# A change to a kernel

A Trainium2 kernel in Tile. Each change is traced through the code before it is run; then its result is given, and at the end why.

## The inputs

The reference program's inputs, by name, type and shape:

~~~text
L0_attn_a_x: float32 [8, 512, 128]
L0_attn_a_time_maa_x: float32 [128]
L0_attn_a_time_maa_w: float32 [128]
L0_attn_a_time_maa_k: float32 [128]
L0_attn_a_time_maa_v: float32 [128]
L0_attn_a_time_maa_r: float32 [128]
L0_attn_a_time_maa_g: float32 [128]
L0_attn_a_time_maa_w1: float32 [128, 160]
L0_attn_a_time_maa_w2: float32 [5, 32, 128]
L0_attn_a_time_decay: float32 [128]
L0_attn_a_time_decay_w1: float32 [128, 64]
L0_attn_a_time_decay_w2: float32 [64, 128]
L0_attn_a_time_faaaa: float32 [16, 8]
L0_attn_a_W_r: float32 [128, 128]
L0_attn_a_W_k: float32 [128, 128]
L0_attn_a_W_v: float32 [128, 128]
L0_attn_a_W_g: float32 [128, 128]
L0_attn_a_W_o: float32 [128, 128]
L0_attn_a_ln_gamma: float32 [128]
L0_attn_a_ln_beta: float32 [128]
L0_attn_b_Wq: float32 [128, 128]
L0_attn_b_Wk: float32 [128, 128]
L0_attn_b_Wv: float32 [128, 128]
L0_attn_b_Wo: float32 [128, 128]
L0_attn_b_Wqp: float32 [128, 128]
L0_attn_b_Wkp: float32 [128, 128]
L0_attn_b_lambda_raw: float32 [16]
L0_ffn_router_w: float32 [8, 128]
L0_ffn_w1: float32 [8, 256, 128]
L0_ffn_w2: float32 [8, 128, 256]
~~~

## The kernel

This version passes the check below.

~~~python
import math
from contextlib import ExitStack
import concourse.bass as bass
import concourse.tile as tile
from concourse import mybir
from concourse._compat import with_exitstack
FP = mybir.dt.float32
FR = mybir.dt.float32r
BF = mybir.dt.bfloat16
U32 = mybir.dt.uint32
AF = mybir.ActivationFunctionType
ALU = mybir.AluOpType
AX = mybir.AxisListType
PSUM = bass.MemoryType.PSUM
B, T, C = 8, 512, 128
H, K = 16, 8
NT = T // 128
E, F = 8, 256
LN_EPS = 1e-5
GN_EPS = 1e-5 * 8**2
AMP_EPS = 1e-6
SCALE = 1.0 / math.sqrt(K)
PI = 3.1415925
MASKED = -1e30
LOWEST = -3e38
ROUND = 2.0**23
TRIG, LOGS, GELU = "silu_and_others", "natural_log_exp_and_others", "gelu_and_others"
PAIR = 2
TILES = PAIR * T * 2 // 128 + E - 1
COLS = dict(ident=128, tie=64, mean=128, iota=TILES + 1, which=2, reset=E * PAIR * NT)
MIX_COLS = dict(sel=64, block=128, center=128, pmean=128)
BF_COLS = dict(mask=T, before=128, ones=128)
def columns(table):
    at, n = {}, 0
    for name, w in table.items():
        at[name] = slice(n, n + w)
        n += w
    return at, n
@with_exitstack
def hybrid_layer_kernel(
    ctx: ExitStack,
    tc: tile.TileContext,
    x: bass.AP,
    vecs: bass.AP,
    maa_w1: bass.AP,
    maa_w2: bass.AP,
    dec_w1: bass.AP,
    dec_w2: bass.AP,
    w_rkvgo: bass.AP,
    w_attn: bass.AP,
    w_ao: bass.AP,
    router: bass.AP,
    experts: bass.AP,
    consts: bass.AP,
    mix_consts: bass.AP,
    bf_consts: bass.AP,
    out: bass.AP,
    qk_dram: bass.AP,
    mv_dram: bass.AP,
    av_dram: bass.AP,
    xs0_dram: bass.AP,
    xs1_dram: bass.AP,
    ys0_dram: bass.AP,
    ys1_dram: bass.AP,
):
    nc = tc.nc
    xs_dram, ys_dram = (xs0_dram, xs1_dram), (ys0_dram, ys1_dram)
    V, G, A, PE, SP = nc.vector, nc.gpsimd, nc.scalar, nc.tensor, nc.sync
    cp = ctx.enter_context(tc.tile_pool(name="const", bufs=1))
    me = ctx.enter_context(tc.tile_pool(name="moe", bufs=1))
    at = ctx.enter_context(tc.tile_pool(name="feat", bufs=1))
    pe_ = ctx.enter_context(tc.tile_pool(name="pe", bufs=1, space=PSUM))
    pm_ = ctx.enter_context(tc.tile_pool(name="pm", bufs=2, space=PSUM))
    def const(name, shape, src=None, dtype=FP, eng=None, pool=None):
        t = (pool or cp).tile(shape, dtype, tag=name, name=name)
        if src is not None:
            (eng or SP).dma_start(t, src)
        return t
    def bank(name, pool=None, tag="e"):
        return (pool or pe_).tile([128, T], FP, tag=tag, name=name)
    xb = [cp.tile([128, NT, C], FP, tag=f"x{b}", name=f"x{b}") for b in range(B)]
    def load_x(b):
        SP.dma_start(xb[b], x[b].rearrange("(t p) c -> p t c", p=128))
    load_x(0)
    cols, n_cols = columns(COLS)
    cst = const("cst", [128, n_cols], consts, eng=A)
    ident, head_mean = cst[:, cols["ident"]], cst[:, cols["mean"]]
    vec = const("vec", [128, 11], vecs, eng=A)
    maa_x, maa_f, decay, u = vec[:, 0:1], vec[:, 1:6], vec[:, 6:7], vec[:, 7:8]
    gamma, beta, lam_c = vec[:, 8:9], vec[:, 9:10], vec[:, 10:11]
    rwt = const("rwt", [128, E], router)
    wv = const("wv", [128, C], w_attn[:, 4 * C : 5 * C])
    wao = const("wao", [128, C], w_ao)
    bcols, n_bcols = columns(BF_COLS)
    in_bf = const("in_bf", [128, n_bcols], dtype=BF)
    def filled(name, shape, value):
        t = const(name, shape)
        G.memset(t, value)
        return t
    neg_half = filled("neg_half", [128, NT], -0.5)
    euler = filled("euler", [128, PAIR * NT], math.e)
    ones = filled("ones", [128, 1], 1.0)
    amp_eps = filled("amp_eps", [128, 1], AMP_EPS)
    gn_eps = filled("gn_eps", [128, 1], GN_EPS)
    wah = const("wah", [128, 4 * C], dtype=FR)
    wal = const("wal", [128, 4 * C], dtype=FR)
    with tc.tile_pool(name="parts", bufs=1) as pp:
        wa = const("wa", [128, 4 * C], w_attn[:, 0 : 4 * C], pool=pp)
        V.tensor_copy(wah, wa)
        V.tensor_tensor(wal, wa, wah.bitcast(FP), ALU.subtract)
        fb = const("fb", [128, n_bcols], bf_consts, pool=pp)
        V.tensor_copy(in_bf, fb)
        zero = const("zero", [128, C], pool=pp)
        G.memset(zero, 0.0)
        for i in range(2):
            SP.dma_start(
                xs_dram[i].rearrange("(j p) c -> p j c", p=128), zero.unsqueeze(1).to_broadcast([128, TILES, C])
            )
    visit = dict(table=None, load=None, acts=[])
    def follows(ins, before):
        tc.add_manual_dep(
            ins, before.name,
            mybir.DependencyInfo(mybir.DependencyClass.NoSync, mybir.DependencyReason.DATA),
            reason="activation tables",
        )
    def act(table, *args, **kw):
        if table != visit["table"]:
            load = A.preload_act_table_set(table).ins
            for ins in [visit["load"]] * (visit["load"] is not None) + visit["acts"]:
                follows(load, ins)
            visit.update(table=table, load=load, acts=[])
        ins = A.activation(*args, **kw).ins
        follows(ins, visit["load"])
        visit["acts"].append(ins)
    act(GELU, lam_c, lam_c, AF.Tanh)
    G.tensor_scalar(lam_c, lam_c, -0.25, None, ALU.mult)
    G.tensor_scalar(gamma, gamma, -0.25, None, ALU.mult)
    G.tensor_scalar(beta, beta, 0.5, None, ALU.mult)
    def normalized(b, pool, tag="xn", bufs=1):
        def tile_(name, shape, bufs=1):
            return pool.tile([128, NT, *shape], FP, tag=tag + name, name=tag + name, bufs=bufs)
        st, mv, rs, xn = tile_("st", [6]), tile_("mv", [2]), tile_("rs", []), tile_("", [C], bufs)
        for t in range(NT):
            V.bn_stats(st[:, t, :], xb[b][:, t, :])
        for t in range(NT):
            V.bn_aggr(mv[:, t, :], st[:, t, :])
        G.tensor_scalar(rs, mv[:, :, 1], LN_EPS, None, ALU.add)
        G.tensor_tensor(rs, rs, neg_half, ALU.pow)
        for t in range(NT):
            V.tensor_scalar(
                xn[:, t, :], xb[b][:, t, :], mv[:, t, 0:1], rs[:, t : t + 1], ALU.subtract, ALU.mult
            )
        return xn
    def transposed(xn, p):
        for t in range(NT):
            PE.transpose(p[:, t * 128 : (t + 1) * 128], xn[:, t, :], ident)
        return p
    def product(p, wh, wl, xh, xl):
        PE.matmul(p, wh, xh, start=True, stop=False)
        PE.matmul(p, wh, xl, start=False, stop=False)
        PE.matmul(p, wl, xh, start=False, stop=True)
    def run(*lists):
        n = max(map(len, lists), default=0)
        done = [0] * len(lists)
        for i in range(n):
            for k, steps in enumerate(lists):
                while done[k] * n < (i + 1) * len(steps):
                    steps[done[k]]()
                    done[k] += 1
    def last_of_pool():
        return next(
            i for i in reversed(nc.cur_bb.bb.instructions)
            if i.engine == mybir.EngineType.Pool and "Tensor" in type(i).__name__
        )
    group_of = [0]
    def small(name, shape, dtype=FP, bufs=1):
        return me.tile([128, *shape], dtype, tag=f"{name}{len(shape)}", name=name, bufs=bufs)
    def selected(lg, TT):
        other = lg.unsqueeze(2).to_broadcast([128, TT, E, E])
        own = lg.unsqueeze(3).to_broadcast([128, TT, E, E])
        front = small("front", [PAIR * NT, E, E], BF)[:, 0:TT]
        level = small("level", [PAIR * NT, E, E], BF)[:, 0:TT]
        V.tensor_tensor(level, other, own, ALU.is_equal)
        V.tensor_tensor(front, other, own, ALU.is_gt)
        flat = level.rearrange("p t e f -> p t (e f)")
        G.tensor_tensor(flat, flat, cst[:, cols["tie"]].unsqueeze(1).to_broadcast([128, TT, E * E]), ALU.mult)
        G.tensor_tensor(front, front, level, ALU.add)
        ahead = small("ahead", [PAIR * NT, E])[:, 0:TT]
        V.tensor_reduce(ahead, front, AX.X, ALU.add)
        sel = small("sel", [2, PAIR * NT, E])[:, :, 0:TT]
        V.tensor_tensor(
            sel, ahead.unsqueeze(1).to_broadcast([128, 2, TT, E]),
            cst[:, cols["which"]].unsqueeze(2).unsqueeze(3).to_broadcast([128, 2, TT, E]), ALU.is_equal,
        )
        return sel
    def weights(lg, sel, TT):
        own = small("own", [2, PAIR * NT, E])[:, :, 0:TT]
        V.tensor_tensor(own, sel, lg.unsqueeze(1).to_broadcast([128, 2, TT, E]), ALU.mult)
        g = small("gate", [2, PAIR * NT], bufs=3)[:, :, 0:TT]
        V.tensor_reduce(g, own, AX.X, ALU.add)
        d = small("d", [PAIR * NT])[:, 0:TT]
        V.tensor_tensor(d, g[:, 1], g[:, 0], ALU.subtract)
        G.tensor_tensor(d, euler[:, 0:TT], d, ALU.pow)
        V.tensor_scalar(g[:, 0], d, 1.0, None, ALU.add)
        V.reciprocal(g[:, 0], g[:, 0])
        V.tensor_tensor(g[:, 1], d, g[:, 0], ALU.mult)
        return g
    def moe(bs, last):
        turn = group_of[0] % 2
        group_of[0] += 1
        xs, ys = xs_dram[turn], ys_dram[turn]
        TT = NT * len(bs)
        n_tiles = TT * 2 + E - 1
        w = {"xn": []}
        lg = small("lg", [PAIR * NT, E], bufs=2)[:, 0:TT]
        def norm(k):
            xn = normalized(bs[k], me, "xg", 2)
            w["xn"].append(xn)
            xnt = me.tile([128, T], FP, tag="xgt", name="xgt")
            A.copy(xnt, transposed(xn, bank("pt")))
            pl = bank("pl")
            for t in range(NT):
                PE.matmul(
                    pl[:, t * E : (t + 1) * E], xnt[:, t * 128 : (t + 1) * 128], rwt, start=True, stop=True
                )
            V.tensor_copy(lg[:, k * NT : (k + 1) * NT], pl[:, : NT * E].rearrange("p (t e) -> p t e", e=E))
        def rank():
            w["sel"] = sel = selected(lg, TT)
            w["m"] = m = small("m", [E, PAIR * NT], BF)[:, :, 0:TT]
            V.tensor_tensor(m.rearrange("p e t -> p t e"), sel[:, 0], sel[:, 1], ALU.add)
        def place():
            sel, m = w["sel"], w["m"]
            p = bank("pp")
            before, total = (
                p[:, i * E * TT : (i + 1) * E * TT].rearrange("p (e t) -> p e t", e=E) for i in range(2)
            )
            PE.matmul(before, in_bf[:, bcols["before"]], m, start=True, stop=True)
            PE.matmul(total, in_bf[:, bcols["ones"]], m, start=True, stop=True)
            sums = small("sums", [E, PAIR * NT])[:, :, 0:TT]
            reset = cst[:, cols["reset"]].rearrange("p (e t) -> p e t", e=E)[:, :, 0:TT]
            V.tensor_copy(sums, total)
            incl = small("incl", [E, PAIR * NT])[:, :, 0:TT]
            for e in range(E):
                V.tensor_tensor_scan(incl[:, e, :], reset[:, e, :], sums[:, e, :], 0.0, ALU.mult, ALU.add)
            ends = small("ends", [3, E])
            V.tensor_scalar(ends[:, 0], incl[:, :, TT - 1], 1.0 / 128, 63.5 / 128, ALU.mult, ALU.add)
            V.tensor_scalar(ends[:, 0], ends[:, 0], ROUND, ROUND, ALU.add, ALU.subtract)
            V.tensor_tensor_scan(
                ends[:, 1], ones.to_broadcast([128, E]), ends[:, 0], 0.0, ALU.mult, ALU.add
            )
            V.tensor_tensor(ends[:, 2], ends[:, 1], ends[:, 0], ALU.subtract)
            V.tensor_tensor(incl, incl, sums, ALU.subtract)
            V.scalar_tensor_tensor(
                incl, ends[:, 2].unsqueeze(2).to_broadcast([128, E, TT]), 128.0, incl, ALU.mult, ALU.add
            )
            V.tensor_tensor(incl, incl, before, ALU.add)
            own = small("own", [2, PAIR * NT, E])[:, :, 0:TT]
            slot = incl.rearrange("p e t -> p t e").unsqueeze(1).to_broadcast([128, 2, TT, E])
            V.tensor_tensor(own, sel, slot, ALU.mult)
            at_ = small("at", [2, PAIR * NT])[:, :, 0:TT]
            V.tensor_reduce(at_, own, AX.X, ALU.add)
            w["slot"] = slots = small("slots", [2, PAIR * NT], U32, bufs=3)[:, :, 0:TT]
            V.tensor_copy(slots, at_)
            of = small("of", [TILES, E])[0:1, 0:n_tiles]
            V.tensor_tensor(
                of, ends[0:1, 1].unsqueeze(1).to_broadcast([1, n_tiles, E]),
                cst[0:1, cols["iota"]][:, 0:n_tiles].unsqueeze(2).to_broadcast([1, n_tiles, E]), ALU.is_le,
            )
            tile_of = small("tile_of", [TILES])[0:1, 0:n_tiles]
            V.tensor_reduce(tile_of, of, AX.X, ALU.add)
            w["expert"] = expert = small("expert", [TILES], U32, bufs=3)[0:1, 0:n_tiles]
            V.tensor_scalar(expert, tile_of, E - 1.0, None, ALU.min)
        def weigh():
            w["gate"] = weights(lg, w["sel"], TT)
        def scatter(k, t, i):
            q = k * NT + t
            with tc.issue_after(last_of_pool()):
                ins = G.indirect_dma_start(
                    xs, bass.IndirectOffsetOnAxis(ap=w["slot"][:, i, q : q + 1], axis=0), w["xn"][k][:, t, :], None,
                    bounds_check=n_tiles * 128 - 1,
                ).ins
            key = f"slots of {bs[0]} {last}"
            tc.declare_no_dep(ins, group=key, reason="other slots")
            tc.add_to_no_dep_group(key, ins)
        def fetch(p):
            js = range(2 * p, min(2 * p + 2, n_tiles))
            if p % 2 == 0:
                n = min(4, n_tiles - 2 * p)
                xt = me.tile([128, 4, C], FP, tag="xs", name="xs", bufs=2)
                SP.dma_start(xt[:, 0:n], xs[256 * p : 256 * p + 128 * n].rearrange("(j p) c -> p j c", p=128))
                w["xt", p // 2] = xt, n
            w["wt", p] = []
            for j in js:
                e = SP.value_load(w["expert"][0:1, j : j + 1], min_val=0, max_val=E - 1)
                wt_ = me.tile([128, 2 * F], FP, tag="wt", name="wt", bufs=6)
                SP.dma_start(wt_, experts[bass.ds(e * 128, 128), :])
                w["wt", p].append(wt_)
        def up(p):
            if p % 2 == 0:
                xt, n = w["xt", p // 2]
                px = bank("px", pm_)
                for j in range(n):
                    PE.transpose(px[:, j * 128 : (j + 1) * 128], xt[:, j, :], ident)
                w["xT"] = me.tile([128, 4 * C], FP, tag="xT", name="xT", bufs=2)
                A.copy(w["xT"][:, 0 : n * 128], px[:, 0 : n * 128])
            ws = w["wt", p]
            ph = bank("ph", pm_)
            for j in range(len(ws)):
                s = (2 * (p % 2) + j) * 128
                for i in range(2):
                    r = (2 * j + i) * 128
                    PE.matmul(
                        ph[:, r : r + 128], ws[j][:, i * 128 : (i + 1) * 128], w["xT"][:, s : s + 128],
                        start=True, stop=True,
                    )
            w["h", p] = h = me.tile([128, T], FP, tag="h", name="h", bufs=3)
            act(GELU, h[:, 0 : len(ws) * 256], ph[:, 0 : len(ws) * 256], AF.Gelu)
        def down(p):
            h, ws = w.pop(("h", p)), w.pop(("wt", p))
            py = bank("py", pm_)
            n = len(ws)
            for j in range(n):
                for i in range(2):
                    r = (2 * j + i) * 128
                    PE.matmul(
                        py[:, j * 128 : (j + 1) * 128], h[:, r : r + 128], ws[j][:, F + i * 128 : F + (i + 1) * 128],
                        start=(i == 0), stop=(i == 1),
                    )
            yb = me.tile([128, 2, C], FP, tag="yb", name="yb", bufs=4)
            A.copy(yb[:, 0:n].rearrange("p j c -> p (j c)"), py[:, 0 : n * 128])
            SP.dma_start(ys[256 * p : 256 * p + 128 * n].rearrange("(j p) c -> p j c", p=128), yb[:, 0:n])
        def collect(k, t, i):
            b, q = bs[k], k * NT + t
            yg = me.tile([128, C], FP, tag="yg", name="yg", bufs=6)
            with tc.issue_after(last_of_pool()):
                G.indirect_dma_start(
                    yg, None, ys, bass.IndirectOffsetOnAxis(ap=w["slot"][:, i, q : q + 1], axis=0),
                    bounds_check=n_tiles * 128 - 1,
                )
            V.scalar_tensor_tensor(
                xb[b][:, t, :], yg, w["gate"][:, i, q : q + 1], xb[b][:, t, :], ALU.mult, ALU.add
            )
            if last and t == NT - 1 and i == 1:
                SP.dma_start(out[b].rearrange("(t p) c -> p t c", p=128), xb[b])
        n_pairs = -(-n_tiles // 2)
        ks = range(len(bs))
        sort = [lambda k=k: norm(k) for k in ks] + [rank, place, weigh]
        each = [(k, t, i) for k in ks for t in range(NT) for i in range(2)]
        scatters = [lambda a=a: scatter(*a) for a in each]
        def tiles(lo, hi):
            lo, hi = (min(3 * i, n_pairs) for i in (lo, hi))
            def step(p):
                if p == lo:
                    fetch(p)
                if p < hi:
                    up(p)
                if p > lo:
                    down(p - 1)
                if p + 1 < hi:
                    fetch(p + 1)
            return [lambda p=p: step(p) for p in range(lo, hi + 1)]
        return sort, scatters, tiles, [lambda a=a: collect(*a) for a in each]
    def dense(b):
        w = {}
        TT = NT
        def norm():
            xn = normalized(b, me, "xg", 2)
            w["xT"] = me.tile([128, T], FP, tag="xgt", name="xgt")
            A.copy(w["xT"], transposed(xn, bank("pt")))
        def gates():
            xnt = w["xT"]
            pl = bank("pl")
            for t in range(NT):
                PE.matmul(
                    pl[:, t * E : (t + 1) * E], xnt[:, t * 128 : (t + 1) * 128], rwt, start=True, stop=True
                )
            lg = small("lg", [PAIR * NT, E], bufs=2)[:, 0:TT]
            V.tensor_copy(lg, pl[:, : NT * E].rearrange("p (t e) -> p t e", e=E))
            sel = selected(lg, TT)
            g = weights(lg, sel, TT)
            w["gate"] = gate = small("all_gates", [NT, E])
            own = small("own", [2, PAIR * NT, E])[:, :, 0:TT]
            V.tensor_tensor(own, sel, g.unsqueeze(3).to_broadcast([128, 2, TT, E]), ALU.mult)
            V.tensor_tensor(gate, own[:, 0], own[:, 1], ALU.add)
        def fetch(e):
            w["wt", e] = wt_ = me.tile([128, 2 * F], FP, tag="wt", name="wt", bufs=6)
            SP.dma_start(wt_, experts[e * 128 : (e + 1) * 128, :])
        def up(e):
            for i in range(2):
                ph = bank("ph", pm_)
                PE.matmul(ph, w["wt", e][:, i * 128 : (i + 1) * 128], w["xT"], start=True, stop=True)
                w["h", e, i] = h = me.tile([128, T], FP, tag="h", name="h", bufs=3)
                act(GELU, h, ph, AF.Gelu)
        def down(e):
            py = bank("py")
            for t in range(NT):
                s = slice(t * 128, (t + 1) * 128)
                for i in range(2):
                    PE.matmul(
                        py[:, s], w["h", e, i][:, s], w["wt", e][:, F + i * 128 : F + (i + 1) * 128],
                        start=(i == 0), stop=(i == 1),
                    )
            for t in range(NT):
                V.scalar_tensor_tensor(
                    xb[b][:, t, :], py[:, t * 128 : (t + 1) * 128], w["gate"][:, t, e : e + 1], xb[b][:, t, :],
                    ALU.mult, ALU.add,
                )
                if e == E - 1:
                    SP.dma_start(out[b, t * 128 : (t + 1) * 128], xb[b][:, t, :])
        def step(e):
            if e < E:
                fetch(e)
                up(e)
            if e > 0:
                down(e - 1)
        return [norm, gates] + [lambda e=e: step(e) for e in range(E + 1)]
    class Group:
        def __init__(self, bs, last):
            self.sort, self.scatters, self.tiles, self.collects = moe(bs, last)
    def features(b):
        w = {}
        def norm():
            xn = normalized(b, at)
            p = transposed(xn, bank("pt"))
            w["xnt"] = xnt = at.tile([128, T], FP, tag="xnt", name="xnt")
            A.copy(xnt, p)
            w["xh"] = at.tile([128, T], FR, tag="xh", name="xh")
            A.copy(w["xh"], p)
            w["xl"] = at.tile([128, T], FR, tag="xl", name="xl")
            V.tensor_tensor(w["xl"], xnt, w["xh"].bitcast(FP), ALU.subtract)
        def projected(i):
            p = bank("pj")
            s = slice(i * C, (i + 1) * C)
            product(p, wah[:, s], wal[:, s], w["xh"], w["xl"])
            return p
        def wide(tag):
            return at.tile([128, 2, T], FP, tag=tag, name=tag)
        def part(f, full, times=1.0):
            hi = at.tile([128, 2, T], FR, tag="hi", name="hi")
            G.tensor_scalar(hi, full, times, 1.0, ALU.mult, ALU.mult)
            lo = at.tile([128, 2, T], FR, tag="lo", name="lo")
            V.scalar_tensor_tensor(lo, full, times, hi.bitcast(FP), ALU.mult, ALU.subtract)
            for i, src in enumerate((hi, lo)):
                r = 24 * i + 8 * f
                for side in range(2):
                    SP.dma_start(
                        qk_dram[b, side, r : r + 8].rearrange("d h t -> h d t"), src[:, side, :].bitcast(FP)
                    )
        def raws():
            w["raw"], w["y"] = wide("t1"), wide("t2")
            for i in range(2):
                p = projected(i)
                A.copy(w["raw"][:, i, :], p)
                A.activation(w["y"][:, i, :], p, AF.Abs)
            part(0, w["raw"])
        def values():
            p = bank("pv")
            for t in range(NT):
                s = slice(t * 128, (t + 1) * 128)
                PE.matmul(p[:, s], w["xnt"][:, s], wv, start=True, stop=True)
            v = at.tile([128, T], FP, tag="v", name="v")
            A.copy(v, p)
            SP.dma_start(av_dram[b], v.rearrange("p (t c) -> p t c", c=C))
        def softplus():
            raw, y = w["raw"], w["y"]
            act(LOGS, y, y, AF.Exp, scale=-1.0)
            w["amp"], w["d"] = amp, d = wide("t3"), wide("t4")
            act(LOGS, amp, y, AF.Ln, bias=ones)
            V.tensor_scalar(d, y, 1.0, 1.0, ALU.add, ALU.subtract)
            G.tensor_tensor(d, y, d, ALU.subtract)
            V.scalar_tensor_tensor(d, raw, 0.0, d, ALU.max, ALU.add)
            V.tensor_tensor(amp, amp, d, ALU.add)
            A.activation(y, amp, AF.Square)
            w["m"] = wide("t1")
            for i in range(2):
                p = bank("pq")
                PE.matmul(p, head_mean, y[:, i, :], start=True, stop=True)
                A.activation(w["m"][:, i, :], p, AF.Identity, bias=amp_eps)
        def normed():
            y, amp, d = w["y"], w["amp"], w["d"]
            act(LOGS, y, w["m"], AF.Ln)
            act(LOGS, y, y, AF.Exp, scale=-0.5)
            A.activation(d, y, AF.Square)
            V.tensor_tensor(d, w["m"], d, ALU.mult)
            V.scalar_tensor_tensor(y, d, 3.0, y, ALU.subtract, ALU.mult)
            for i, c in enumerate((lam_c, neg_half[:, 0:1])):
                V.scalar_tensor_tensor(amp[:, i, :], amp[:, i, :], c, y[:, i, :], ALU.mult, ALU.mult)
        def tanhs():
            w["th"] = wide("t1")
            for i in range(2):
                act(GELU, w["th"][:, i, :], projected(2 + i), AF.Tanh)
        def phases():
            th, sn, amp = w["th"], wide("t4"), w["amp"]
            act(TRIG, sn, th, AF.Sin, scale=PI)
            act(TRIG, th, th, AF.Sin, scale=PI / 2)
            V.tensor_tensor(sn, sn, amp, ALU.mult)
            part(2, sn)
            A.activation(th, th, AF.Square)
            V.scalar_tensor_tensor(th, th, 0.5, amp, ALU.subtract, ALU.mult)
            part(1, th, -2.0)
        return [norm, raws, values], [softplus, normed], [tanhs], [phases]
    firsts = [Group((2 * g, 2 * g + 1), False) for g in range(B // 2)]
    seconds = [Group(bs, True) for bs in ((0, 1), (2, 3), (4, 5), (6,))]
    none = ([], [], [], [])
    taken = [
        (firsts[0], 3, {3: (0, 4), 4: (4, 16)}, {4: (0, 2), 5: (2, 4)}, {6: (0, 8), 7: (8, 16)}),
        (firsts[1], 5, {5: (0, 4), 6: (4, 16)}, {6: (0, 2), 7: (2, 4)}, {8: (0, 16)}),
        (firsts[2], 7, {7: (0, 4), 8: (4, 16)}, {8: (0, 2), 10: (2, 4)}, {10: (0, 8), 11: (8, 16)}),
        (firsts[3], 9, {9: (0, 4), 10: (4, 16)}, {12: (0, 2), 14: (2, 4)}, {14: (0, 8), 15: (8, 16)}),
        (seconds[0], 13, {13: (0, 6), 14: (6, 16)}, {16: (0, 2), 18: (2, 4)}, {18: (0, 6), 19: (6, 12), 20: (12, 16)}),
        (seconds[1], 17, {17: (0, 6), 18: (6, 16)}, {20: (0, 2), 22: (2, 4)}, {22: (0, 6), 23: (6, 12), 24: (12, 16)}),
        (seconds[2], 21, {21: (0, 6), 22: (6, 16)}, {24: (0, 4)}, {24: (0, 16)}),
        (seconds[3], 23, {24: (0, 8)}, {}, {}),
    ]
    def beside(turn):
        sort, scatters, tiles_, collects = [], [], [], []
        for group, sorted_, scattered, tiled, collected in taken:
            if turn in collected:
                lo, hi = collected[turn]
                collects += group.collects[lo:hi]
            if turn == sorted_:
                sort += group.sort
            if turn in scattered:
                lo, hi = scattered[turn]
                scatters += group.scatters[lo:hi]
            if turn in tiled:
                tiles_ += group.tiles(*tiled[turn])
        return sort, scatters, tiles_, collects
    with (
        tc.tile_pool(name="rwc", bufs=1) as rc,
        tc.tile_pool(name="rw1", bufs=1) as rw,
        tc.tile_pool(name="rw2", bufs=2) as rw2,
        tc.tile_pool(name="pmm", bufs=3, space=PSUM) as mm,
        tc.tile_pool(name="prc", bufs=1, space=PSUM) as pr,
        tc.tile_pool(name="pyt", bufs=1, space=PSUM) as py,
    ):
        mcols, n_mcols = columns(MIX_COLS)
        mst = const("mst", [128, n_mcols], mix_consts, eng=A, pool=rc)
        sel_j = mst[:, mcols["sel"]].rearrange("p (a m) -> p a m", a=2)
        block, center, pmean = (mst[:, mcols[n]] for n in ("block", "center", "pmean"))
        mw1 = const("mw1", [128, 160], maa_w1, eng=A, pool=rc)
        mw2a = const("mw2a", [128, C], maa_w2[0:128, :], eng=A, pool=rc)
        mw2b = const("mw2b", [32, C], maa_w2[128:160, :], eng=A, pool=rc)
        dw1 = const("dw1", [128, 64], dec_w1, eng=A, pool=rc)
        dw2 = const("dw2", [64, C], dec_w2, eng=A, pool=rc)
        wt = const("wt", [128, 5, C], w_rkvgo, eng=A, pool=rc)
        w_r, w_k, w_v, w_g, w_o = (wt[:, i, :] for i in range(5))
        for b in range(1, B):
            load_x(b)
        kept = {}
        def mix_inputs(b):
            w = {}
            def mbank(name):
                return bank(name, mm, "mm")
            def norm():
                xn = normalized(b, rw)
                xnt = rw2.tile([128, T + 1], FP, tag="xnt", name="xnt")
                G.memset(xnt[:, 0:1], 0.0)
                A.copy(xnt[:, 1 : T + 1], transposed(xn, mbank("pt")))
                w["xn"] = xnt[:, 1 : T + 1]
                w["xx"] = xx = rw.tile([128, T], FP, tag="xx", name="xx")
                G.tensor_tensor(xx, xnt[:, 0:T], w["xn"], ALU.subtract)
                w["xm"] = rw.tile([128, T], FP, tag="xm", name="xm")
                V.scalar_tensor_tensor(w["xm"], xx, maa_x, w["xn"], ALU.mult, ALU.add)
            def tanhs():
                pa = mbank("pa")
                PE.matmul(pa, mw1[:, 0:128], w["xm"], start=True, stop=True)
                w["ma"] = rw.tile([128, T], FP, tag="ma", name="ma")
                act(GELU, w["ma"], pa, AF.Tanh)
                pb = mbank("pb")
                PE.matmul(pb[0:32, :], mw1[:, 128:160], w["xm"], start=True, stop=True)
                w["mb"] = rw.tile([32, T], FP, tag="mb", name="mb")
                act(GELU, w["mb"], pb[0:32, :], AF.Tanh)
            def mixed(f):
                pf = mbank("pf")
                if f < 4:
                    s = slice(32 * f, 32 * f + 32)
                    PE.matmul(pf, mw2a[s, :], w["ma"][s, :], start=True, stop=True)
                else:
                    PE.matmul(pf, mw2b, w["mb"], start=True, stop=True)
                xf = rw.tile([128, T], FP, tag="xf", name="xf", bufs=3)
                V.scalar_tensor_tensor(xf, pf, maa_f[:, f : f + 1], w["xx"], ALU.add, ALU.mult)
                G.tensor_tensor(xf, xf, w["xn"], ALU.add)
                w[f] = xf
            def projected(f, weight):
                p = mbank("p")
                PE.matmul(p, weight, w[f], start=True, stop=True)
                return p
            def decays():
                pd = mbank("pd")
                PE.matmul(pd[0:64, :], dw1, w[0], start=True, stop=True)
                w["td"] = rw.tile([64, T], FP, tag="td", name="td")
                act(GELU, w["td"], pd[0:64, :], AF.Tanh)
            def kept_as(name, f, weight):
                p = projected(f, weight)
                w[name] = rw2.tile([128, T], FP, tag=name, name=name)
                A.copy(w[name], p)
            def values():
                kept_as("vt", 2, w_v)
                for m in range(4):
                    SP.dma_start(mv_dram[b, :, :, m].rearrange("h a t -> a h t"), w["vt"][32 * m : 32 * m + 32])
                w["vr"] = []
                src = mv_dram[b].rearrange("h a m t -> h (a m t)")
                for jp in range(K // 2):
                    vr = rw.tile([128, 2, T], FP, tag="vr", name="vr", bufs=5)
                    SP.dma_start(
                        vr.rearrange("p j t -> p (j t)"),
                        src[:, 2 * jp * T : (2 * jp + 2) * T].unsqueeze(1).to_broadcast([H, K, 2 * T]),
                    )
                    w["vr"].append(vr)
            def bonus():
                w["ruk"] = rw2.tile([128, T], FP, tag="ruk", name="ruk")
                V.scalar_tensor_tensor(w["ruk"], w["rt"], u, w["kt"], ALU.mult, ALU.mult)
            def gate():
                p = projected(4, w_g)
                w["g"] = rw2.tile([128, T], FP, tag="g", name="g")
                act(GELU, w["g"], p, AF.Tanh, scale=0.5)
                V.scalar_tensor_tensor(w["g"], w["g"], 1.0, p, ALU.add, ALU.mult)
            def exps():
                pw = mbank("pw")
                PE.matmul(pw, dw2, w["td"], start=True, stop=True)
                wd = rw2.tile([128, T], FP, tag="wd", name="wd")
                act(LOGS, wd, pw, AF.Exp, bias=decay)
                act(LOGS, wd, wd, AF.Exp, scale=-1.0)
                w["wd"] = wd
                kept[b] = w
            return [
                norm,
                tanhs,
                lambda: (mixed(0), mixed(2)),
                lambda: (decays(), mixed(1)),
                lambda: (values(), mixed(3)),
                lambda: (kept_as("kt", 1, w_k), mixed(4)),
                lambda: (kept_as("rt", 3, w_r), bonus(), gate()),
            ], [exps]
        def recur(b):
            w = kept[b]
            kvs = []
            def states(jp):
                if jp == 0:
                    w["yt"] = bank("yt", py, "yt")
                yt = w["yt"]
                kv = rw.tile([128, 2, T], FP, tag="kv", name="kv", bufs=3)
                V.tensor_tensor(kv, w["vr"][jp], w["kt"].unsqueeze(1).to_broadcast([128, 2, T]), ALU.mult)
                S = rw.tile([128, 2, T + 1], FP, tag="S", name="S", bufs=2)
                G.memset(S[:, :, 0:1], 0.0)
                for j in range(2):
                    V.tensor_tensor_scan(S[:, j, 1 : T + 1], w["wd"], kv[:, j, :], 0.0, ALU.mult, ALU.add)
                G.tensor_tensor(kv, S[:, :, 0:T], w["rt"].unsqueeze(1).to_broadcast([128, 2, T]), ALU.mult)
                kvs.append(kv)
                if jp % 2:
                    for m in range(4):
                        PE.matmul(
                            yt[32 * m : 32 * m + 32, :], sel_j[:, jp // 2, :], kvs[-2 + m // 2][:, m % 2, :],
                            start=(jp == 1), stop=(jp == 3),
                        )
            def centered():
                p = bank("pb", pr)
                PE.matmul(p, block, w["ruk"], start=True, stop=True)
                y = rw.tile([128, T], FP, tag="yn", name="y")
                V.tensor_tensor(y, p, w["vt"], ALU.mult)
                V.tensor_tensor(y, w["yt"], y, ALU.add)
                w["yc"] = yc = bank("yc", py, "yt")
                PE.matmul(yc, center, y, start=True, stop=True)
                sq = rw.tile([128, T], FP, tag="sq", name="sq")
                A.activation(sq, yc, AF.Square)
                w["p"] = bank("pv", pr)
                PE.matmul(w["p"], pmean, sq, start=True, stop=True)
            def normed():
                ri = rw.tile([128, T], FP, tag="sq", name="ri")
                act(LOGS, ri, w["p"], AF.Ln, bias=gn_eps)
                act(LOGS, ri, ri, AF.Exp, scale=-0.5)
                yn = rw.tile([128, T], FP, tag="yn", name="yn")
                A.activation(yn, ri, AF.Square)
                V.scalar_tensor_tensor(yn, w["p"], GN_EPS, yn, ALU.add, ALU.mult)
                V.scalar_tensor_tensor(ri, yn, 3.0, ri, ALU.subtract, ALU.mult)
                V.scalar_tensor_tensor(yn, w["yc"], gamma, ri, ALU.mult, ALU.mult)
                V.scalar_tensor_tensor(yn, yn, beta, w["g"], ALU.add, ALU.mult)
                po = bank("po", pr)
                for t in range(NT):
                    s = slice(t * 128, (t + 1) * 128)
                    PE.matmul(po[:, s], yn[:, s], w_o, start=True, stop=True)
                V.tensor_tensor(xb[b], po.rearrange("p (t c) -> p t c", c=C), xb[b], ALU.add)
            return [lambda jp=jp: states(jp) for jp in range(K // 2)] + [centered], [normed]
        for i in range(B + 1):
            r1 = mix_inputs(i) if i < B else ([], [])
            r2 = recur(i - 1) if 0 <= i - 1 < B else ([], [])
            p = features(i - 7) if 0 <= i - 7 < B else none
            sort, scatters, tiles_, collects = beside(i)
            run(r1[0], sort + scatters if sort else scatters, collects, r2[0], p[0])
            run(tiles_)
            run(r1[1] + p[1], r2[1])
            run(p[2])
            run(p[3])
    with (
        tc.tile_pool(name="atc", bufs=1) as ac,
        tc.tile_pool(name="at2", bufs=2) as at2,
        tc.tile_pool(name="ate", bufs=4) as ae,
        tc.tile_pool(name="atsa", bufs=2, space=PSUM) as psa,
        tc.tile_pool(name="atsb", bufs=2, space=PSUM) as psb,
        tc.tile_pool(name="ato", bufs=1, space=PSUM) as po_,
    ):
        NB = 4
        qs = [ac.tile([128, 4, T], FR, tag=f"qs{i}", name=f"qs{i}") for i in range(NB)]
        ks = [ac.tile([128, 4, T], FR, tag=f"ks{i}", name=f"ks{i}") for i in range(NB)]
        for i in range(NB):
            V.tensor_copy(ks[i][96:98].rearrange("p h t -> p (h t)"), ones[96:98].to_broadcast([2, 4 * T]))
        va = ac.tile([128, NT, H, 32], FP, tag="va", name="va")
        G.memset(va, 0.0)
        G.memset(va[:, :, :, 8:9], 1.0)
        mask_of_query = in_bf[:, bcols["mask"]]
        def load_v(b):
            v = at2.tile([128, NT, C], FP, tag="v", name="v", bufs=1)
            SP.dma_start(v, av_dram[b])
            A.copy(va[:, :, :, 0:8].rearrange("p t h d -> p (t h) d"), v.rearrange("p t (h d) -> p (t h) d", d=K))
        def load(n):
            b, g = divmod(n, 4)
            hs = slice(4 * g, 4 * g + 4)
            q, k = qs[n % NB], ks[n % NB]
            for dst, side, src in (
                (q[0:48], 0, slice(0, 48)), (k[0:48], 1, slice(0, 48)), (k[48:96], 1, slice(0, 48)),
                (q[48:72], 0, slice(24, 48)), (q[72:96], 0, slice(0, 24)),
            ):
                SP.dma_start(dst.bitcast(FP), qk_dram[b, side, src, hs, :])
        def maxima(n):
            q, k = qs[n % NB], ks[n % NB]
            top = at2.tile([128, 4, NT], FP, tag="top", name="top", bufs=2)
            def block(h, ibs):
                sc = bank("sa", psa)
                for ib in ibs:
                    at0 = 256 if ib == 1 else 0
                    w = max(256, (ib + 1) * 128)
                    PE.matmul(
                        sc[:, at0 : at0 + w], q[0:96, h, ib * 128 : (ib + 1) * 128], k[0:96, h, 0:w],
                        start=True, stop=True,
                    )
                for ib in ibs:
                    at0 = 256 if ib == 1 else 0
                    w = (ib + 1) * 128
                    masked = at2.tile([128, T], BF, tag="masked", name="masked")
                    V.tensor_tensor_reduce(
                        masked[:, 0:w], sc[:, at0 : at0 + w], mask_of_query[:, T - w : T], 1.0, LOWEST,
                        ALU.add, ALU.max, top[:, h, ib : ib + 1],
                    )
            def end():
                p = bank("pm")
                PE.transpose(p[0:16, 0:128], top.rearrange("p h i -> p (h i)"), ident)
                m = at2.tile([16, 2, 128], FR, tag="m", name="m")
                A.mul(m[:, 0, :], p[0:16, 0:128], -1.0)
                V.scalar_tensor_tensor(
                    m[:, 1, :], p[0:16, 0:128], -1.0, m[:, 0, :].bitcast(FP), ALU.mult, ALU.subtract
                )
                for i in range(2):
                    SP.dma_start(
                        q[96 + i : 97 + i].rearrange("p h (i t) -> p (h i) t", i=NT).bitcast(FP),
                        m[:, i, :].bitcast(FP),
                    )
            return [(lambda h=h, ibs=ibs: block(h, ibs)) for h in range(4) for ibs in ((0, 1), (2,), (3,))], end
        ao_of = {}
        def attend(n):
            b, g = divmod(n, 4)
            q, k = qs[n % NB], ks[n % NB]
            po = bank("po", po_, "po")
            exs = {}
            def block(jb, hp):
                i0 = jb * 128
                n = T - i0
                ex = ae.tile([128, 2, T], FP, tag="ex", name="ex")
                d = 0 if n >= 256 else 128
                for a in range(2):
                    h = 2 * hp + a
                    sc = bank("sb", psb)
                    PE.matmul(
                        sc[:, 0 : n + d], k[0:98, h, i0 : i0 + 128], q[0:98, h, T - n - d : T], start=True, stop=True
                    )
                    act(LOGS, ex[:, a, 0:n], sc[:, d : d + n], AF.Exp, scale=SCALE)
                G.affine_select(
                    ex[:, :, 0:128], ex[:, :, 0:128], pattern=[[0, 2], [1, 128]], compare_op=ALU.is_ge, fill=0.0,
                    base=0, channel_multiplier=-1,
                )
                exs[jb, hp] = ex
            def mix(jb):
                i0 = jb * 128
                for h in range(4):
                    PE.matmul(
                        po[32 * h : 32 * h + 32, i0:T], va[:, jb, 4 * g + h, :], exs[jb, h // 2][:, h % 2, 0 : T - i0],
                        start=(jb == 0), stop=(jb == NT - 1),
                    )
            def end():
                os_ = at2.tile([128, T], FP, tag="os", name="os")
                A.copy(os_, po)
                pt = bank("pto")
                for t in range(NT):
                    PE.transpose(pt[:, t * 128 : (t + 1) * 128], os_[:, t * 128 : (t + 1) * 128], ident)
                pq = pt.rearrange("p (t h d) -> p (t h) d", t=NT, h=4)
                rec = at2.tile([128, NT * 4], FP, tag="rec", name="rec")
                V.reciprocal(rec, pq[:, :, 8])
                if g == 0:
                    ao_of[b] = at2.tile([128, NT, 4, 4 * K], FP, tag="ao", name="ao", bufs=1)
                ao = ao_of[b]
                V.tensor_tensor(
                    ao[:, :, g, :].rearrange("p t (h d) -> p t h d", d=K),
                    pt.rearrange("p (t h d) -> p t h d", t=NT, h=4)[:, :, :, 0:K],
                    rec.rearrange("p (t h) -> p t h", h=4).unsqueeze(3).to_broadcast([128, NT, 4, K]),
                    ALU.mult,
                )
                if g < 3:
                    return
                pa = bank("pa")
                for t in range(NT):
                    PE.transpose(
                        pa[:, t * 128 : (t + 1) * 128], ao[:, t, :, :].rearrange("p g d -> p (g d)"), ident
                    )
                aot = at2.tile([128, T], FP, tag="os", name="aot")
                A.copy(aot, pa)
                pw = bank("pw")
                for t in range(NT):
                    s = slice(t * 128, (t + 1) * 128)
                    PE.matmul(pw[:, s], aot[:, s], wao, start=True, stop=True)
                V.tensor_tensor(xb[b], pw.rearrange("p (t c) -> p t c", c=C), xb[b], ALU.add)
            return block, mix, end
        UNITS = 4 * B
        def tops(*units):
            steps = []
            for n in units:
                if n < UNITS:
                    blocks, end = maxima(n)
                    steps += blocks + [end]
            return steps
        load_v(0)
        for n in range(4):
            load(n)
        run(tops(0, 1, 2))
        following = features(2)
        run(following[0])
        for i in range(B):
            p = following or none
            following = features(i + 3) if i + 3 < B else none
            u = 4 * i
            for g in range(4):
                n = u + g
                half = g // 2
                if g % 2 == 0:
                    sort, scatters, tiles_, collects = beside(B + 1 + 2 * i + half)
                    m = 0 if sort else len(scatters) // 2
                    c = len(collects) if sort else len(collects) // 2
                    beside_ = (
                        (collects[:c], scatters[:m], sort + (p[1] if half == 0 else following[0])),
                        (collects[c:], scatters[m:]),
                    )
                if g == 0 and i > 0:
                    load_v(i)
                if g == 2:
                    run(tiles_ + p[2], tops(n + 2, n + 3))
                    run(p[3])
                block, mix, end = attend(n)
                steps = []
                for j in range(8):
                    jb, hp = divmod(j, 2)
                    steps.append(lambda jb=jb, hp=hp: block(jb, hp))
                    if j % 2 == 0 and j > 0:
                        steps.append(lambda jb=jb: mix(jb - 1))
                steps.append(lambda: mix(NT - 1))
                run(steps, tops(n + 3) if g in (0, 3) else [], *beside_[g % 2])
                end()
                if n + 4 < UNITS:
                    load(n + 4)
        run(seconds[3].tiles(0, 4), dense(7))
        run(seconds[3].collects)
def _constants(np):
    def filled(table):
        at, n = columns(table)
        return at, np.zeros((128, n), np.float32)
    head = np.arange(128) // K
    same = (head[:, None] == head[None, :]).astype(np.float32)
    e, t, at = np.arange(E), np.arange(PAIR * NT), np.arange(128)
    cols, c = filled(COLS)
    c[:, cols["ident"]] = np.eye(128)
    c[:, cols["tie"]] = (e[None, :] < e[:, None]).astype(np.float32).reshape(1, 64)
    c[:, cols["mean"]] = same / K
    c[:, cols["iota"]] = np.arange(TILES + 1)
    c[:, cols["which"]] = np.arange(2)
    c[:, cols["reset"]] = np.broadcast_to(t > 0, (E, PAIR * NT)).reshape(1, -1)
    order = _order(np)
    phead = head[order]
    psame = (phead[:, None] == phead[None, :]).astype(np.float32)
    mcols, m = filled(MIX_COLS)
    sel = np.zeros((128, 2, 32), np.float32)
    for a in range(2):
        sel[at, a, 16 * a + head] = 1.0
    m[:, mcols["sel"]] = sel.reshape(128, 64)
    m[:, mcols["block"]] = head[:, None] == phead[None, :]
    m[:, mcols["center"]] = np.eye(128) - psame / K
    m[:, mcols["pmean"]] = psame / K
    bcols, f = filled(BF_COLS)
    mask = np.zeros((128, T), np.float32)
    mask[:, T - 128 :] = np.where(at[None, :] <= at[:, None], 0.0, MASKED)
    f[:, bcols["mask"]] = mask
    f[:, bcols["before"]] = at[:, None] < at[None, :]
    f[:, bcols["ones"]] = 1.0
    return c, m, f
def _order(np):
    order = np.zeros(C, np.int64)
    for h in range(H):
        for j in range(K):
            order[32 * (j % 4) + 16 * (j // 4) + h] = h * K + j
    return order
def kernel(**inputs):
    import numpy as np
    import concourse.bacc as bacc
    from concourse.bass_utils import run_bass_kernel_spmd
    a = {n: np.asarray(v) for n, v in inputs.items()}
    p, q = "L0_attn_a_", "L0_attn_b_"
    order = _order(np)
    consts, mix_consts, bf_consts = _constants(np)
    w1 = a["L0_ffn_w1"].transpose(0, 2, 1)
    w2 = a["L0_ffn_w2"].reshape(E, C, 2, 128).transpose(0, 3, 2, 1).reshape(E, 128, 2 * C)
    laid = {
        "x": a[p + "x"],
        "vecs": np.stack(
            [a[p + "time_maa_" + n] for n in "xwkvrg"]
            + [a[p + "time_decay"], a[p + "time_faaaa"].reshape(C), a[p + "ln_gamma"][order], a[p + "ln_beta"][order]]
            + [np.repeat(a[q + "lambda_raw"], K)],
            axis=1,
        ),
        "maa_w1": a[p + "time_maa_w1"],
        "maa_w2": a[p + "time_maa_w2"].reshape(160, C),
        "dec_w1": a[p + "time_decay_w1"],
        "dec_w2": a[p + "time_decay_w2"],
        "w_rkvgo": np.stack(
            [a[p + "W_r"], a[p + "W_k"], a[p + "W_v"][:, order], a[p + "W_g"][:, order], a[p + "W_o"][order]], axis=1
        ),
        "w_attn": np.concatenate([a[q + n] for n in ("Wq", "Wk", "Wqp", "Wkp", "Wv")], axis=1),
        "w_ao": a[q + "Wo"],
        "router": a["L0_ffn_router_w"].T,
        "experts": np.concatenate([w1, w2], axis=2).reshape(E * 128, 2 * F),
        "consts": consts,
        "mix_consts": mix_consts,
        "bf_consts": bf_consts,
    }
    nc = bacc.Bacc("TRN2", target_bir_lowering=False, num_devices=1)
    arrays, args = {}, []
    for name, v in laid.items():
        v = np.ascontiguousarray(v)
        arrays[f"in_{name}_dram"] = v
        args.append(
            nc.dram_tensor(f"in_{name}_dram", v.shape, mybir.dt.from_np(v.dtype), kind="ExternalInput").ap()
        )
    args.append(nc.dram_tensor("out_dram", (B, T, C), FP, kind="ExternalOutput").ap())
    for name, shape in (
        ("qk_dram", (B, 2, 6 * K, H, T)),
        ("mv_dram", (B, H, 2, 4, T)),
        ("av_dram", (B, 128, NT, C)),
        ("xs0_dram", (TILES * 128, C)),
        ("xs1_dram", (TILES * 128, C)),
        ("ys0_dram", (TILES * 128, C)),
        ("ys1_dram", (TILES * 128, C)),
    ):
        args.append(nc.dram_tensor(name, shape, FP, kind="Internal").ap())
    with tile.TileContext(nc, schedule_with_timeline_sim=True) as tc:
        hybrid_layer_kernel(tc, *args)
    r = run_bass_kernel_spmd(nc, [arrays], core_ids=[0])
    return r.results[0]["out_dram"]
~~~

## The check

Each version is built for the chip and then run in the instruction-level simulator with its race detector on. The run must end, and the outputs must be finite and agree with the reference within bounds. A version can fail by a data race, a semaphore race, a deadlock, NaN or inf, wrong values, a read of memory that it has not written, or a refusal by the build. The simulator fills memory that was never written with NaN and refuses most reads of bytes that still belong to an earlier tile. Tile gives a tile its slot at its first write; tiles of one tag take their slots in the order in which the code first writes them, while other ready work may be reordered; a deadlock over slots is found when the kernel is built. The race detector takes semaphore waits and drains, with what follows from them, as order. Queue order serves between TensorE's matmuls and transposes, except in the row-tile case below; on another engine it does not order a compute instruction's write after an earlier compute instruction's read, whatever the distance. It also counts as data races, when nothing orders them, two engines on one PSUM bank and 32-partition quadrant, reads included; two matmuls from different row tiles of one tiling mode into one bank and quadrant; and two Pool instructions in which different Q7 cores both read or both write the same 16 partitions, the cores being counted from each operand's start partition. A wait on an engine's compute instruction covers its earlier compute instructions. Most reads of SBUF or PSUM bytes last written under another tensor's name are refused, padding included.

## Change 1, to the kernel above

~~~diff
--- before.py
+++ after.py
@@ -28,7 +28,7 @@
 PAIR = 2
 TILES = PAIR * T * 2 // 128 + E - 1
 COLS = dict(ident=128, tie=64, mean=128, iota=TILES + 1, which=2, reset=E * PAIR * NT)
-MIX_COLS = dict(sel=64, block=128, center=128, pmean=128)
+MIX_COLS = dict(part=4, sel=64, block=128, center=128, pmean=128)
 BF_COLS = dict(mask=T, before=128, ones=128)
 def columns(table):
     at, n = {}, 0
@@ -134,8 +134,11 @@
         visit["acts"].append(ins)
     act(GELU, lam_c, lam_c, AF.Tanh)
     G.tensor_scalar(lam_c, lam_c, -0.25, None, ALU.mult)
-    G.tensor_scalar(gamma, gamma, -0.25, None, ALU.mult)
-    G.tensor_scalar(beta, beta, 0.5, None, ALU.mult)
+    G.tensor_scalar(gamma, gamma, -0.5, None, ALU.mult)
+    def sigmoid(dst, src, scale):
+        act(LOGS, dst, src, AF.Exp, scale=-scale)
+        act(LOGS, dst, dst, AF.Ln, bias=ones[0 : dst.shape[0]])
+        act(LOGS, dst, dst, AF.Exp, scale=-1.0)
     def normalized(b, pool, tag="xn", bufs=1):
         def tile_(name, shape, bufs=1):
             return pool.tile([128, NT, *shape], FP, tag=tag + name, name=tag + name, bufs=bufs)
@@ -547,6 +550,14 @@
         w_r, w_k, w_v, w_g, w_o = (wt[:, i, :] for i in range(5))
         for b in range(1, B):
             load_x(b)
+        for col, n, w2, picks in (
+            (maa_f, 4, mw2a, mst[:, mcols["part"]]), (maa_f[:, 4:5], 1, mw2b, ones[0:32]), (decay, 1, dw2, ones[0:64])
+        ):
+            sums = bank("sums")
+            PE.matmul(sums[:, 0:n], w2, picks, start=True, stop=True)
+            V.tensor_tensor(col[:, 0:n], col[:, 0:n], sums[:, 0:n], ALU.subtract)
+        for m in (mw2a, mw2b, dw2):
+            G.tensor_scalar(m, m, 2.0, None, ALU.mult)
         kept = {}
         def mix_inputs(b):
             w = {}
@@ -566,11 +577,11 @@
                 pa = mbank("pa")
                 PE.matmul(pa, mw1[:, 0:128], w["xm"], start=True, stop=True)
                 w["ma"] = rw.tile([128, T], FP, tag="ma", name="ma")
-                act(GELU, w["ma"], pa, AF.Tanh)
+                sigmoid(w["ma"], pa, 2.0)
                 pb = mbank("pb")
                 PE.matmul(pb[0:32, :], mw1[:, 128:160], w["xm"], start=True, stop=True)
                 w["mb"] = rw.tile([32, T], FP, tag="mb", name="mb")
-                act(GELU, w["mb"], pb[0:32, :], AF.Tanh)
+                sigmoid(w["mb"], pb[0:32, :], 2.0)
             def mixed(f):
                 pf = mbank("pf")
                 if f < 4:
@@ -590,7 +601,7 @@
                 pd = mbank("pd")
                 PE.matmul(pd[0:64, :], dw1, w[0], start=True, stop=True)
                 w["td"] = rw.tile([64, T], FP, tag="td", name="td")
-                act(GELU, w["td"], pd[0:64, :], AF.Tanh)
+                sigmoid(w["td"], pd[0:64, :], 2.0)
             def kept_as(name, f, weight):
                 p = projected(f, weight)
                 w[name] = rw2.tile([128, T], FP, tag=name, name=name)
@@ -614,8 +625,8 @@
             def gate():
                 p = projected(4, w_g)
                 w["g"] = rw2.tile([128, T], FP, tag="g", name="g")
-                act(GELU, w["g"], p, AF.Tanh, scale=0.5)
-                V.scalar_tensor_tensor(w["g"], w["g"], 1.0, p, ALU.add, ALU.mult)
+                sigmoid(w["g"], p, 1.0)
+                V.tensor_tensor(w["g"], w["g"], p, ALU.mult)
             def exps():
                 pw = mbank("pw")
                 PE.matmul(pw, dw2, w["td"], start=True, stop=True)
@@ -885,6 +896,7 @@
     phead = head[order]
     psame = (phead[:, None] == phead[None, :]).astype(np.float32)
     mcols, m = filled(MIX_COLS)
+    m[:, mcols["part"]] = at[:, None] // 32 == np.arange(4)
     sel = np.zeros((128, 2, 32), np.float32)
     for a in range(2):
         sel[at, a, 16 * a + head] = 1.0
~~~

### Trace

1. The hunks.
- `MIX_COLS` gains `part=4` in front; `mst` widens to 452 columns; the other slices move by 4.
- `gamma` is scaled by -0.5; `beta` is no longer scaled; `sigmoid` is added: three LOGS activations, bias `ones[0 : dst.shape[0]]`.
- A new loop: three `bank("sums")` tiles (pool `pe_`, tag "e", bufs=1), a matmul each, a VectorE subtract into `vec` columns; then GpSimd doubles `mw2a`, `mw2b`, `dw2`.
- `ma`, `mb`, `td`: Tanh becomes `sigmoid(..., 2.0)`.
- `gate`: `sigmoid(g, p, 1.0)`, then `g * p`.
- `_constants` fills `part`.

2. Constants. `filled(MIX_COLS)` and the kernel both use `columns`, so `sel` is 4:68, `block` 68:196, `center` 196:324, `pmean` 324:452 on both sides. `at[:, None] // 32 == np.arange(4)` is [128, 4], and `at` is `np.arange(128)` there. `mst` grows by 16 bytes per partition, and fp32 starts stay element-aligned.

3. Algebra of tanh. `sigmoid` gives exp(-ln(1 + exp(-scale·x))) = σ(scale·x). With scale 2, tanh(x) = 2σ(2x) − 1. `mixed(f)` computes pf[c] = Σ over k in slice f of mw2a[k,c]·ma[k]. With doubled weights it yields Σ w·(tanh + 1), so Σ w has to be removed.
- Trip 1: `sums[:, 0:4]` = mw2a.T @ part, so column f is Σ over k in 32f..32f+31 of mw2a[k,c]. `col[:, 0:4]` is `vec[:, 1:5]`, f = 0..3. It matches `s = slice(32 * f, 32 * f + 32)`.
- Trip 2: mw2b [32,128] against `ones[0:32]`, into `vec[:, 5:6]` = `maa_f[:, 4:5]`.
- Trip 3: dw2 [64,128] against `ones[0:64]`, into `decay`, the bias of `Exp` in `exps`.
Are the sums taken from undoubled weights? The matmuls are written before `G.tensor_scalar(m, m, 2.0, ...)`, so the doubling is a write after a TensorE read on the same tile, which Tile orders by semaphore. The correction is exact.

4. Algebra of the gate. Old g = (tanh(p/2) + 1)·p = 2·silu(p), with gamma·(-0.25) and beta·0.5. In `normed`, `ri` becomes (v·r² − 3)·r ≈ −2r. Old: (yc·γ·(−0.25)·(−2r) + 0.5β)·2·silu = (yc·γ·r + β)·silu. New: (yc·γ·(−0.5)·(−2r) + β)·silu, the same value.

5. Overflow. Exp(−2x) leaves fp32 for x below about −44, Exp(−p) for p below about −88. The arguments are projections of layer-normalised rows of 128 channels. The input scales are not printed, so this rests on ordinary weights; such magnitudes are unlikely. For large positive x the chain gives Ln(1) = 0 and Exp(0) = 1, finite. The Trainium skill, "ScalarE: Activation LUTs", gives exp a budget of 400 ULP, about 5e-5 relative at worst, and lists exp and ln in one set. An absolute error of this size in tanh is multiplied by the second weights; the bound of the check is not printed. Wrong values remain a small possibility.

6. Legality of new operands.
- Matmul outputs of 4 and 1 fp32 columns go to PSUM partitions 0..127. Both operands start at partition 0 with equal contraction: 128, 32, 64.
- `V.tensor_tensor(col, col, sums)` has one PSUM input and one SBUF input, so no pair of SBUF inputs in different quadrants.
- GpSimd touches SBUF only; input and output are the same tile from partition 0, so each core keeps its own 16 partitions. The three tiles are distinct.
- The bias `ones[0:32]`, `ones[0:64]`, `ones[0:128]` covers the partitions of `dst`; `ones` is written by `filled` before `sigmoid` is called.
- `V.tensor_tensor(g, g, p)` has one PSUM input.

7. Bank "e" in the new loop. Three tiles take the single slot in turn: matmul writes, VectorE reads only the written columns 0:n, release, next. Do row tiles of differing size collide in that bank? Matmul 2 gets the slot only after the subtract of trip 1, which waited on matmul 1, so the order is by semaphore. Each has `start=True`. The earlier GpSimd writes to `vec` touch columns 8 and 10; the subtracts touch 1..6, and all readers of these (`mixed`, `exps`) are written later. No earlier reader of columns 1..6 exists. The inputs are DMAs and `ones`, with no dependence on a later tile of tag "e".

8. PSUM readers in `gate`. ScalarE reads `p` in the first Exp; VectorE reads `p` after the third activation writes `g`. The wait on that instruction covers the earlier read, so two engines never share the bank unordered. In `tanhs` and `decays` only the first activation reads PSUM; the in-place follow-ups are same-tile dependencies that Tile tracks.

9. Table visits. `act` makes each new load follow all activations of the previous visit, in code order. Before the change, turn i opened a GELU visit at `tanhs`. Now the first `run` holds LOGS activations, `run(tiles_)` GELU, the third `run` LOGS, `p[2]` GELU, `p[3]` TRIG. The first `run` contains no other `act`: `p[0]` uses `A.activation(..., AF.Abs)` and copies, `sort` uses `A.copy`. The Trainium skill names abs and copy among the fillers of every set.

10. Can the added edges close a cycle? Every edge runs from a later-written instruction to an earlier-written one. A cycle needs a tile whose release is written after a reallocation beyond `bufs`. Apart from the three `sums` tiles of step 7, the `tile()` calls and their last readers are unchanged except within one step: `ma` and `mb` are still last read in `mixed`, `td` in `exps`, `g` in `normed` of the next turn. For `g` (rw2, bufs=2): turn i writes g(i) while g(i−1) is live; g(i−2) was released in turn i−1. Turn 0 uses slot 0, turn 1 slot 1, turn 7 slot 1 after g(5), freed in turn 6. `td` (bufs=1): td(i−1) is freed by the matmul in `exps` of turn i−1, written earlier. For "mm" (bufs=3), pa and pb are freed by the first Exp, which needs only the LOGS load and its `dst` slot. Turns without `tiles_`, such as 0 to 3, stay in one LOGS visit with no load between them, which removes ordering but adds no wait; releases still point backwards in code order.

11. Removed instructions. The scaling of `beta` carried no wait that another instruction needs; `beta` comes from the DMA into `vec`, which its reader still depends on. `last_of_pool()` is first called in turn 3 and finds GpSimd tensor instructions written earlier.

12. Weighing. The algebra closes in steps 3 and 4, slots and table order in 9 and 10, banks in 7 and 8. The riskiest new access is the in-place doubling of `mw2a`, `mw2b`, `dw2` against the summing matmuls; it is closed by `PE.matmul(sums[:, 0:n], w2, picks, ...)` standing before the doubling loop on tracked tiles. What remains is possible only: accuracy of the exp-ln chain, overflow on extreme inputs, a build objection to the narrow matmuls. The forecast is a pass.

Verdict before the run: it passes the check (chance of passing: 80 in 100).

### Result

The version passed the check.

## Why change 1 passed

A near version failed with a data race:

~~~text
PsumBankConflict: PSUM bank conflict (core 0): PE WRITE(sums_168) and the earlier PE WRITE(sums_168) both use PSUM bank 0, partitions 0-31, and nothing orders them: the earlier instruction is PE instruction #6 and engine PE is only synchronized with PE instructions through #4. PSUM collision: two Tensor Engine matmuls from different row tiles (stationary operands at SBUF partitions 0 and 32, tiling mode 32x128) write the same PSUM bank quadrant (partitions 0-127 and 0-127) without ordering. The PE array runs different row tiles of one tiling mode concurrently; on trn2 this is NRT error 1004 (PSUM_COLLISION) at 4 or more fp32 columns per matmul and silently wrong sums at 1-2 columns.
[cut]
~~~

From that version to this one:

~~~diff
--- before.py
+++ after.py
@@ -29,5 +29,5 @@
 TILES = PAIR * T * 2 // 128 + E - 1
 COLS = dict(ident=128, tie=64, mean=128, iota=TILES + 1, which=2, reset=E * PAIR * NT)
-MIX_COLS = dict(sel=64, block=128, center=128, pmean=128)
+MIX_COLS = dict(part=4, sel=64, block=128, center=128, pmean=128)
 BF_COLS = dict(mask=T, before=128, ones=128)
 def columns(table):
@@ -551,12 +551,10 @@
         for b in range(1, B):
             load_x(b)
-        sums = bank("sums")
-        for f in range(4):
-            s = slice(32 * f, 32 * f + 32)
-            PE.matmul(sums[:, f : f + 1], mw2a[s, :], ones[s], start=True, stop=True)
-        PE.matmul(sums[:, 4:5], mw2b, ones[0:32], start=True, stop=True)
-        PE.matmul(sums[:, 5:6], dw2, ones[0:64], start=True, stop=True)
-        V.tensor_tensor(maa_f, maa_f, sums[:, 0:5], ALU.subtract)
-        V.tensor_tensor(decay, decay, sums[:, 5:6], ALU.subtract)
+        for col, n, w2, picks in (
+            (maa_f, 4, mw2a, mst[:, mcols["part"]]), (maa_f[:, 4:5], 1, mw2b, ones[0:32]), (decay, 1, dw2, ones[0:64])
+        ):
+            sums = bank("sums")
+            PE.matmul(sums[:, 0:n], w2, picks, start=True, stop=True)
+            V.tensor_tensor(col[:, 0:n], col[:, 0:n], sums[:, 0:n], ALU.subtract)
         for m in (mw2a, mw2b, dw2):
             G.tensor_scalar(m, m, 2.0, None, ALU.mult)
@@ -899,4 +897,5 @@
     psame = (phead[:, None] == phead[None, :]).astype(np.float32)
     mcols, m = filled(MIX_COLS)
+    m[:, mcols["part"]] = at[:, None] // 32 == np.arange(4)
     sel = np.zeros((128, 2, 32), np.float32)
     for a in range(2):
~~~

The easiest place to break was the new block that sums the rows of `mw2a` in four groups of 32. The near version used `PE.matmul(sums[:, f : f + 1], mw2a[s, :], ones[s], ...)`, whose operands start at partitions 0, 32, 64 and 96: four row tiles of one tiling mode into one `sums` bank. The message names stationary operands at partitions 0 and 32, mode 32x128, likely the trips f = 0 and f = 1. The rule stands in the message and in the Trainium skill, "PSUM — Partial Sum Buffer": unordered TensorE writes from different row tiles of one tiling mode into one bank and quadrant collide; at 1-2 columns the sums are silently wrong. Disjoint columns do not help.

This version runs one matmul over all 128 rows, `PE.matmul(sums[:, 0:n], w2, picks, ...)`, with `part` selecting each group. Every operand starts at partition 0. `sums = bank("sums")` inside the loop gives each matmul its own tile on the single slot of tag "e", so the next one waits for the VectorE subtract.

`mixed` also multiplies `mw2a[s, :]` at four row tiles; there each `pf = mbank("pf")` is its own tile, and a bank is reused only after its VectorE read. On the chip this version is not run.

The trace in hindsight. The forecast was right. Steps 6 and 7 decided it: operands start at partition 0, and "Matmul 2 gets the slot only after the subtract of trip 1". Step 12 ranked the doubling of `mw2a`, `mw2b`, `dw2` as the riskiest access; the near version's run shows that the fault lay in the summing matmuls. No step named `part` as what avoids four row tiles in one bank. Step 5 rested on unprinted input scales and an unprinted bound. The pass settles, for the check's inputs in the simulator, the doubts on overflow and accuracy of the exp-ln chain, and shows that the build accepts outputs of 4 and 1 columns.

To carry over. When a change adds several matmuls into one PSUM tile, list the start partition of each one's operands: slices such as `mw2a[s, :]` at 0 and 32 are different row tiles, which queue order does not order, even on disjoint columns. Where they are different row tiles of one tiling mode into one bank and quadrant, check that each has its own tile or that a wait or an explicit drain lies between them.
